# A change to a kernel

A Trainium2 kernel in raw Bass. Each change is traced through the code before it is run; then its result is given, and at the end why.

## The inputs

From the reference program:

~~~python
kernel_name = 'mk_macaron_d2_jaxref_r8_595ff7'
~~~

The reference program's inputs, by name, type and shape:

~~~text
L0_attn_x: float32 [4, 1024, 128]
L0_attn_Wq: float32 [128, 128]
L0_attn_Wk: float32 [128, 128]
L0_attn_Wv: float32 [128, 128]
L0_attn_Wo: float32 [128, 128]
L0_attn_norm_w: float32 [128]
L0_ffn_Wg: float32 [128, 8]
L0_ffn_W1: float32 [8, 128, 256]
L0_ffn_W2: float32 [8, 256, 128]
L1_attn_key_in: float32 [256, 4, 128]
L1_attn_value_in: float32 [256, 4, 128]
L1_attn_ln_g: float32 [128]
L1_attn_ln_b: float32 [128]
L1_attn_Wu: float32 [256, 128]
L1_attn_bu: float32 [256]
L1_attn_Wv: float32 [256, 128]
L1_attn_bv: float32 [256]
L1_attn_Wb: float32 [128, 128]
L1_attn_bb: float32 [128]
L1_attn_qqw: float32 [128]
L1_attn_qqb: float32 [128]
L1_attn_qkw: float32 [128]
L1_attn_qkb: float32 [128]
L1_attn_lqw: float32 [128]
L1_attn_lqb: float32 [128]
L1_attn_lkw: float32 [128]
L1_attn_lkb: float32 [128]
L1_attn_Wo: float32 [128, 256]
L1_attn_bo: float32 [128]
L1_attn_w_rel: float32 [127]
L1_ffn_Wr: float32 [8, 128]
L1_ffn_W1: float32 [8, 128, 512]
L1_ffn_b1: float32 [8, 512]
L1_ffn_W2: float32 [8, 512, 128]
L1_ffn_b2: float32 [8, 128]
~~~

## The kernel

This version passes the check below. Parts that the changes do not touch are left out, as marked.

~~~python
from contextlib import ExitStack
import concourse.bass as bass
from concourse import mybir
F32 = mybir.dt.float32
BF16 = mybir.dt.bfloat16
F16 = mybir.dt.float16
I32 = mybir.dt.int32
ALU = mybir.AluOpType
ACT = mybir.ActivationFunctionType
AX = mybir.AxisListType.X
ds = bass.ds
P = 128
# ... lines 13 to 23 left out
def program(nc, d, out):
# ... lines 25 to 36 left out
    with ctx:
# ... lines 38 to 126 left out
        BODY = 8
        AHEAD = 4
        YRING = 4
# ... lines 130 to 311 left out
        def ln_scalar(act, s, after=None):
# ... lines 313 to 356 left out
        gathered = [sem(f"gathered{k}") for k in range(BODY)]
# ... lines 358 to 363 left out
        GATHERED, YSTORED, BROUGHT = [[0] for k in range(BODY)], [[0] for r in range(YRING)], [0]
# ... lines 365 to 368 left out
        for name, k in (("moe0", 1), ("moe2", 1), ("moe3", 2), ("moe6", 2)):
# ... lines 370 to 375 left out
            for i in range(BODY):
                mine = [t for t in range(PAIRS[k]) if t % BODY == i]
                GATHERED[i].append(GATHERED[i][-1] + sum(16 * tiles_of(k, t) for t in mine if k == 2))
# ... lines 379 to 393 left out
        def moe(stage, ln, index, FC, w1, w2, wr, bias, top2, order, lg=None):
# ... lines 395 to 403 left out
            s.update(ln=ln, FC=FC, w1=w1, w2=w2, wr=wr, bias=bias, top2=top2, index=index, order=order, K=K, tiles=n)
            s["xdram"], s["ydram"] = xdram[stage], ydram[stage]
            s["layer"] = index
# ... lines 407 to 419 left out
        def moe_tensor(pe, s, weights=(), biases=False):
# ... lines 421 to 424 left out
            if biases:
# ... lines 426 to 471 left out
            def turn(t, c, k, js=(0, 1)):
# ... lines 473 to 475 left out
                else:
                    pe.wait_ge(gathered[k % BODY], GATHERED[k % BODY][s["index"]] + 32 * (c + k // BODY) + 16 * len(js))
# ... lines 478 to 598 left out
        def moe_vector(dve, s, early=None):
# ... lines 600 to 778 left out
            def finish(t, c, k):
                dve.wait_ge(*s.at("down", t + 1 + RINGS["down"]))
                turns = BODY // YRING * c + k // YRING
                if K == 1:
                    dve.wait_ge(scattered[k % YRING], SCATTERED[k % YRING][s["index"]] + 32 * turns)
                else:
                    dve.wait_ge(ystored[k % YRING], YSTORED[k % YRING][s["index"]] + 16 * turns)
# ... lines 786 to 808 left out
        def combine(dve, s, quad, next_stats):
            K, tiles = s["K"], s["order"][QUAD * quad:QUAD * (quad + 1)]
            gates = [small[:, 3, :], small[:, 4, :]]
            for k in range(K):
                for i, t in enumerate(tiles):
# ... lines 814 to 816 left out
                    else:
                        dve.wait_ge(brought[at % TOK], BROUGHT[s["index"]] + 16 * (at // TOK + 1))
# ... lines 819 to 847 left out
        def slots_sync(sp, s):
# ... lines 849 to 855 left out
            for r in range(YRING):
                sp.wait_ge(scattered[r], SCATTERED[r][s["index"] + 1])
# ... lines 858 to 880 left out
        def moe_pool(pool, s, meanwhile=None):
            if s["ln"] is not None:
                pool.wait_ge(*s.at("xrow", 16 * B))
            else:
                for i in range(2):
                    pool.wait_ge(l6[f"xrow{i}"], 16 * (NJ // 2))
            pool.wait_ge(*s.at("idx", 1))
            for t in range(s["pairs"]):
                if t >= AHEAD:
                    pool.wait_ge(*s.at("turned", t - AHEAD + 1))
                for j in range(tiles_of(s["K"], t)):
                    tile = 2 * t + j
                    nc.gpsimd.indirect_dma_start(
                        out=s["xs"][:, 2 * (t % BODY) + j], out_offset=None, in_=s["xdram"],
                        in_offset=bass.IndirectOffsetOnAxis(ap=token[:, tile:tile + 1], axis=0))\
                        .then_inc(gathered[t % BODY], 16)
            if meanwhile is not None:
                meanwhile(pool)
            for r in range(YRING):
                pool.wait_ge(ystored[r], YSTORED[r][s["index"] + 1])
        def slots_pool(pool, s, meanwhile=None):
# ... lines 902 to 917 left out
            for r in range(YRING):
                pool.wait_ge(scattered[r], SCATTERED[r][s["index"] + 1])
# ... lines 920 to 1120 left out
                    cur = ga["S"][:, i % 2] if i > 0 else ga["zero"]
                    dve.wait_ge(gl["update"], n + 1)
                    dve.wait_ge(gl["state"], n + 1)
                    nc.vector.tensor_tensor(ga["tmp"][:, i % 2], cur, bank[5][:, 0:P], ALU.subtract).then_inc(gl["dve"], 1)
                    dve.wait_ge(gl["dve"], n + 1)
                    dve.wait_ge(gl["st2"], n + 2)
                    nc.vector.tensor_scalar(ga["S"][:, (i + 1) % 2], ga["tmp"][:, i % 2], e2, e1, ALU.mult, ALU.mult)\
                        .then_inc(gl["state"], 1)
                for i in range(CH + 1):
                    if i < CH:
                        mask(i)
                    if i >= 1:
                        state(i - 1)
                    if i == CH or (last and i >= 4):
                        continue
                    half, k = 2 * b + 1 + i // 4, (1 + i // 4) % 2
                    if i % 4 == 0:
                        products(half, k, CH * b + i + 1)
                    elif i % 4 == 1:
                        inverses(half, k)
            products(0, 0, 1)
            inverses(0, 0)
            with dve.Fori(0, B - 1) as b:
                batch(b, False)
            batch(B - 1, True)
            ms, rs = nwt[:, S_VAL, :], nwt[:, S_RS, :]
            n = 0
            def done(ins):
                nonlocal n
                n += 1
                ins.then_inc(gl["rs"], 1)
                dve.wait_ge(gl["rs"], n)
            dve.wait_ge(gl["ycopied"], NT + 1)
            done(nc.vector.tensor_scalar(ms, ga["ss"][:], 1.0 / P, 1e-6, ALU.mult, ALU.add))
            newton(done, ms, *(nwt[:, i, :] for i in (S_T, S_Y, S_B)), rs)
            for g, (a, b) in enumerate(next_ln["groups"]):
                for t in range(a, b):
                    nc.vector.scalar_tensor_tensor(x[:, t, :], gy[:, t, :], rs[:, t:t + 1], x[:, t, :], ALU.mult, ALU.add)\
                        .then_inc(gl["add"], 1)
                for t in range(a, b):
                    dve.wait_ge(gl["add"], t + 1)
                    ln_stats(next_ln, [t])
                ln_moments(dve, next_ln, g)
        NJ = L // P
        au = sems("gau", "stat", "chain", "scal", "norm", "moved", "turned", "copied", "high", "low", "b", "bs", "uvp", "uv",
                  "qkp", "qkc", "dve", "z", "zt", "ztc", "o", "add", "rb", "sel", "rows")
        l6 = sems("logits6", "stat", "scal", "norm", "turned", "copied", "lg", "lgc", "hl", "xrow0", "xrow1")
        uv = arena[:, 0:4096].rearrange("p (k n f) -> p k n f", k=2, n=B)
        qk = arena[:, 4096:6144].rearrange("p (k n f) -> p k n f", k=2, n=B)
        bs = arena[:, 6144:7168].rearrange("p (k f) -> p k f", k=2)
        z = arena[:, 7168:9216].rearrange("p (k n f) -> p k n f", k=2, n=B)
        zT = arena[:, 9216:10240].rearrange("p (n c f) -> p n c f", n=B, c=2)
        junk = arena[:, 10240:11520].rearrange("p (a f) -> p a f", a=10)
        kern = sb("kern", [P, 4, 10])
        OFF = [0, 1, 3, 6]
        LAST = NJ - 1
        by_step = lambda ap: ap.rearrange("p (n j f) -> p j n f", n=B, f=P)
        x_step = x[:].rearrange("p (n j) f -> p j n f", n=B)
        step_tiles = lambda j: [NJ * n + j for n in range(B)]
        def gau_pool(pool):
            pool.wait_ge(ld["gau"], LD_GAU)
            for n in range(B):
                for i in range(2):
                    nc.gpsimd.tensor_scalar(rotqk[:, n, P * i:P * i + P], rot[:, n, :], cols[:, 3 + i:4 + i], 0.0,
                                            ALU.mult, ALU.add).then_inc(pr["gau"], 1)
                nc.gpsimd.tensor_copy(bias10[:, OFF[n]:OFF[n] + n + 1], wrel[:, 3 - n:4]).then_inc(pr["gau"], 1)
            nc.gpsimd.tensor_copy(wuvh[:], wuv).then_inc(pr["gau"], 1)
            pool.wait_ge(pr["gau"], 13)
            nc.gpsimd.tensor_tensor(wuvl[:], wuv, wuvh[:], ALU.subtract).then_inc(pr["gau"], 1)
        def gau_select(pool):
            nc.gpsimd.memset(rot_sel, 0.0).then_inc(au["sel"], 1)
            pool.wait_ge(au["sel"], 1)
            for i in range(2):
                nc.gpsimd.tensor_copy(rot_sel[:, i].rearrange("p (q f) -> p q f", q=3)[:, :, 0],
                                      cols[:, 5 + i:6 + i].to_broadcast([P, 3])).then_inc(au["sel"], 1)
        def gau_rows(pool):
            n = 0
            def done(ins):
                nonlocal n
                n += 1
                ins.then_inc(au["rows"], 1)
                pool.wait_ge(au["rows"], n)
            pool.wait_ge(au["rb"], 3)
            done(nc.gpsimd.tensor_copy(rot_hi, rot_f))
            done(nc.gpsimd.tensor_copy(rot_rows[0:32], rot_hi[0:32]))
            done(nc.gpsimd.tensor_tensor(rot_f, rot_f, rot_hi, ALU.subtract))
            done(nc.gpsimd.tensor_copy(rot_hi, rot_f))
            done(nc.gpsimd.tensor_copy(rot_rows[32:64], rot_hi[32:64]))
            done(nc.gpsimd.tensor_tensor(rot_f, rot_f, rot_hi, ALU.subtract))
            done(nc.gpsimd.tensor_copy(rot_rows[64:BR], rot_f[64:BR]))
        GAU_ROWS = 7
        def gau_bias(pe):
            pe.wait_ge(au["sel"], 3)
            for n in range(B):
                for i in range(2):
                    last = nc.tensor.matmul(bank[2 + n // 2][0:BR, 256 * (n % 2) + P * i:256 * (n % 2) + P * i + P],
                                            rot_sel[:, i, :], rot[:, n, :], start=True, stop=True)
            last.then_inc(au["rb"], 1)
        def gau_scalar_bias(act):
            act.wait_ge(au["rb"], 1)
            for i in range(2):
                nc.scalar.activation(rot_f[:, NMAX * i:NMAX * (i + 1)], bank[2 + i][0:BR, :], ACT.Copy).then_inc(au["rb"], 1)
        def rows6_pool(pool, j):
            x6 = xn[:].rearrange("p (n j) f -> p j n f", n=B)[:, j]
            pool.wait_ge(l6["norm"], B * (j + 1))
            if j >= 2:
                pool.wait_ge(l6[f"xrow{j % 2}"], 16 * (j // 2))
            nc.gpsimd.tensor_copy(x6hl[:, j % 2, :, 0:P], x6).then_inc(l6["hl"], 1)
            pool.wait_ge(l6["hl"], 2 * j + 1)
            nc.gpsimd.tensor_tensor(x6hl[:, j % 2, :, P:2 * P], x6, x6hl[:, j % 2, :, 0:P], ALU.subtract)\
                .then_inc(l6["hl"], 1)
        def gau_rows_pool(pool, s):
            for j in range(NJ):
                moe_bring(pool, s, j)
                if j >= 7:
                    rows6_pool(pool, j - 7)
            for j in range(NJ - 7, NJ):
                rows6_pool(pool, j)
        def rows6_sync(sp, s):
            for j in range(NJ):
                sp.wait_ge(l6["hl"], 2 * j + 2)
                sp.dma_start(s["xdram"].rearrange("(n j p) c -> j p n c", n=B, p=P)[j], x6hl[:, j % 2])\
                    .then_inc(l6[f"xrow{j % 2}"], 16)
        def gau_tensor(pe, router):
            pe.wait_ge(au["rows"], GAU_ROWS)
            def base(j):
                pe.wait_ge(au["copied"], j + 1)
                pe.wait_ge(au["high"], j + 1)
                if j >= 4:
                    pe.wait_ge(l6["lgc"], j - 3)
                nc.tensor.matmul(bank[0][:], wbT[:], by_step(xnT)[:, j], start=True, stop=True).then_inc(au["b"], 1)
            def values(j):
                pe.wait_ge(au["low"], j + 1)
                for n in range(B):
                    at = B * j + n
                    ps = bank[1 + n % 2][:]
                    tok = slice(P * j + L * n, P * j + L * n + P)
                    if at >= 2:
                        pe.wait_ge(au["uv"], at - 1)
                    nc.tensor.matmul(ps, ones_bf[0:BR, 0:P], uvrows[:], start=True, stop=False)
                    nc.tensor.matmul(ps, xh[:, tok], wuvh[:], start=False, stop=False)
                    nc.tensor.matmul(ps, xl[:, tok], wuvh[:], start=False, stop=False)
                    nc.tensor.matmul(ps, xh[:, tok], wuvl[:], start=False, stop=True).then_inc(au["uvp"], 1)
            def turn(j):
                pe.wait_ge(au["norm"], B * (j + 1))
                if j >= 1:
                    pe.wait_ge(au["bs"], j)
                for n in range(B):
                    last = nc.tensor.transpose(bank[0][:, P * n:P * n + P], x2n[:, j % 2, n], ident)
                last.then_inc(au["turned"], 1)
            def heads(j):
                pe.wait_ge(au["bs"], j + 1)
                for n in range(B):
                    if n % 2 == 0 and j >= 1:
                        pe.wait_ge(au["qkc"], 2 * (j - 1) + n // 2 + 1)
                    ps = bank[3 + n // 2][:, 256 * (n % 2):256 * (n % 2) + 256]
                    nc.tensor.matmul(ps, ones_bf[0:BR, 0:P], rot_rows[:, 2 * P * n:2 * P * (n + 1)], start=True, stop=False)
                    last = nc.tensor.matmul(ps, bs[:, j % 2, P * n:P * n + P], rotqk[:, n, :], start=False, stop=True)
                    if n % 2:
                        last.then_inc(au["qkp"], 1)
            def turn_z(j):
                pe.wait_ge(au["z"], j + 1)
                if j >= 1:
                    pe.wait_ge(au["ztc"], j)
                for n in range(B):
                    for c in range(2):
# ... lines 1287 to 1543 left out
                if moving:
                    step(S_RS)
                if mixing:
                    mixed_so_far()
                    term(2, 2)
                if moving:
                    moments_so_far()
                    moved(nc.vector.tensor_tensor(one(S_NB), one(S_NEG), one(S_RS), ALU.mult))
                    moved(nc.vector.tensor_tensor(one(S_NB + 1), one(S_NEG), one(S_RS + 1), ALU.mult))
                    moved(nc.vector.tensor_scalar(one(0), one(S_RS), 1.0, None, ALU.add))
                if mixing:
                    mixed(term(2, 3))
                if moving:
                    moments_so_far()
                    if five is not None:
                        nc.vector.memset(credit[:, 16:17], 0.0).then_inc(au["scal"], 1)
                    if six is not None:
                        nc.vector.memset(credit[:, 17:18], 0.0).then_inc(l6["scal"], 1)
                if mixing:
                    mixed_so_far()
                    mixed(term(3, 3))
                    mixed_so_far()
                    nc.vector.tensor_tensor(z[:, par], z[:, par], uv[:, par, :, EH:2 * EH], ALU.mult).then_inc(au["z"], 1)
                    dve.wait_ge(au["z"], j + 1)
            for j in range(-3, NJ + 1):
                five = j + 3 if j + 3 < NJ else None
                six = j - 1 if 0 <= j - 1 < NJ else None
                if five is not None:
                    combine(dve, s, five, stats5)
                if six is not None:
                    add(six)
                scales_and_heads(five, six, j + 1)
        W0 = dict(FC=FC0, w1=(w1h0, w1l0), w2=(w2h0, w2l0), wr=wr0[:], bias=False, top2=False)
        W1 = dict(FC=FC1, w1=(w1h1, w1l1), w2=(w2h1, w2l1), wr=wr1[:], bias=True, top2=True)
        in_order = list(range(NT))
        by_steps = [t for j in range(NJ) for t in step_tiles(j)]
        ln0 = layernorm(x, xn, [GROUP] * B, [(loaded[b], 16) for b in range(B)])
        moe0 = moe("moe0", ln0, 0, **W0, order=in_order)
        ln1 = layernorm(x, xn, [8, 24], halves=True)
        ln2 = layernorm(x, xn, [8, 8, 16])
        moe2 = moe("moe2", ln2, 1, **W0, order=in_order)
        ln3 = layernorm(x, xn, [8, 24])
        moe3 = moe("moe3", ln3, 2, **W1, order=by_steps)
        moe6 = moe("moe6", None, 3, **W1, order=in_order, lg=lg_row)
        moe6["ready"] = [(l6["lgc"], NJ)]
        stored = sem("stored")
        @block.sync
        def _(sp):
            load_sync(sp)
            fill_sync(sp, ln0)
            load_w2(sp)
            slots_sync(sp, moe0)
            slots_sync(sp, moe2)
            moe_rows_sync(sp, moe3)
            moe_sync(sp, moe3)
            rows6_sync(sp, moe6)
            moe_sync(sp, moe6)
            HALF_B = GROUP // 2
            for g in range(2 * B):
                sp.wait_ge(*moe6.at("comb", HALF_B * (g + 1)))
                sp.dma_start(out[g // 2].rearrange("(a p) n -> p a n", p=P)[:, HALF_B * (g % 2):HALF_B * (g % 2 + 1)],
                             x[:, HALF_B * g:HALF_B * (g + 1)]).then_inc(stored, 16)
            sp.wait_ge(stored, 16 * 2 * B)
        @block.gpsimd
        def _(pool):
            nc.gpsimd.memset(ones_bf[:], 1.0).then_inc(pr["pool"], 1)
            nc.gpsimd.memset(ones_f[:], 1.0).then_inc(pr["pool"], 1)
            nc.gpsimd.memset(eps[:], 0.5).then_inc(pr["pool"], 1)
            pool.wait_ge(ld["consts"], 32)
            nc.gpsimd.tensor_copy(ident_bf[:], ident).then_inc(pr["pool"], 1)
            pool.wait_ge(ld["w0"], LD_W0)
            pool.wait_ge(ld["w2"], 16 * E)
            nc.gpsimd.tensor_copy(w1h0[:], st_w1_0).then_inc(pr["w0h"], 1)
            nc.gpsimd.tensor_copy(w2h0[:], st_w2_0).then_inc(pr["w0h"], 1)
            pool.wait_ge(pr["w0h"], 2)
            nc.gpsimd.tensor_tensor(w1l0[:], st_w1_0, w1h0[:], ALU.subtract).then_inc(pr["w0l"], 1)
            nc.gpsimd.tensor_tensor(w2l0[:], st_w2_0, w2h0[:], ALU.subtract).then_inc(pr["w0l"], 1)
            slots_pool(pool, moe0, gau_pool)
            gla_pool(pool)
            rows_pool(pool)
# ... lines 1624 to 1631 stand in the diff
        @block.vector
        def _(dve):
            gla_credits(dve)
            for b in range(B):
                dve.wait_ge(loaded[b], 16)
                ln_stats(ln0, range(GROUP * b, GROUP * (b + 1)))
                ln_moments(dve, ln0, b)
            moe_vector(dve, moe0, split_low)
            combine_all(dve, moe0, ln1)
            dve.wait_ge(pr["gau"], 14)
            gla_vector(dve, ln2)
            dve.wait_ge(pr["rows"], ROWS_DONE)
            moe_vector(dve, moe2)
            combine_all(dve, moe2, ln3)
            moe_vector(dve, moe3)
            gau_vector(dve, moe3)
            moe_vector(dve, moe6)
            combine_all(dve, moe6)
        @block.scalar
        def _(act):
            act.wait_ge(pr["pool"], 4)
            ln_scalar(act, ln0)
            moe_scalar(act, moe0, split_high)
            warm(act, ACT.Silu)
            ln_scalar(act, ln1, gla_queries_scalar(act))
            gla_scalar(act, ln1)
            ln_scalar(act, ln2)
            moe_scalar(act, moe2)
            ln_scalar(act, ln3)
            gau_scalar_bias(act)
            moe_scalar(act, moe3)
            act.wait_ge(ld["gau"], LD_GAU)
            gau_scalar(act)
            moe_scalar(act, moe6)
        @block.tensor
        def _(pe):
            pe.wait_ge(ld["consts"], 32)
            moe_tensor(pe, moe0, [(pr["w0l"], 2)])
            ln_tensor(pe, ln1, gla_queries(pe, ln1))
            gla_tensor(pe, ln1)
            moe_tensor(pe, moe2)
# ... lines 1673 to 1679 stand in the diff
    import numpy as np
    import concourse.bacc as bacc
    from concourse.bass_utils import run_bass_kernel_spmd as run
    a = {k: np.asarray(v) for k, v in inputs.items()}
    c = np.ascontiguousarray
    f = np.float32
    k = np.arange(P)
    consts = np.zeros((P, C_END), f)
    consts[:, C_IDENT:C_IDENT + P] = np.eye(P, dtype=f)
    consts[:, C_NEGMASK:C_NEGMASK + P] = -(k[:, None] <= k[None, :]).astype(f)
    bits = lambda m, v=0x3f80: np.where(m, v, 0).astype(np.uint16)
    consts[:, C_STRICT:C_STRICT + P // 2] = bits(k[:, None] < k[None, :]).view(f)
    consts[:, C_BACK:C_BACK + P // 2] = bits(k[:, None] >= k[None, :], 0xbf80).view(f)
    consts[:, C_SAMEEXP:C_SAMEEXP + P // 2] = bits(k[:, None] % E == k[None, :] % E).view(f)
    consts[:, C_RANK:C_RANK + E] = (E - np.arange(E)).astype(f)[None]
    consts[:, C_RESET:C_RESET + 256] = (np.arange(256) % 32 != 0).astype(f)[None]
    consts[:, C_ROW] = k + a['L0_attn_x'].shape[0] * a['L0_attn_x'].shape[1] // 2 + 1
    half = P // 2
    inv = (f(10000.0) ** (-np.arange(half, dtype=f) / f(half))).astype(f)
    rot = np.zeros((P, 4, P), f)
    i = np.arange(half)
    for n in range(4):
        ang = (f(n) * inv).astype(f)
        s, co = np.sin(ang).astype(f), np.cos(ang).astype(f)
        rot[i, n, i] = co
        rot[i + half, n, i] = -s
        rot[i + half, n, i + half] = co
        rot[i, n, i + half] = s
    T = a['L0_attn_x'].shape[0] * a['L0_attn_x'].shape[1]
    NT = T // P
    PART = NT // 2
    tokens = P * np.arange(NT)[None] + k[:, None] - T // 2
    iotas = np.concatenate([np.broadcast_to(np.repeat(k, PART), (P, P * PART)), tokens, tokens + (tokens >= 0)], 1)
    iotas = np.ascontiguousarray(iotas.astype(np.float16)).view(np.uint16)
    uv = np.concatenate([a['L1_attn_bv'], a['L1_attn_bu']])
    tail = np.concatenate([a['L1_attn_bo'], uv])
    brows = np.concatenate([a['L1_ffn_b2'], np.zeros((E, tail.shape[0]), f)], 1)
    brows[0, -tail.shape[0]:] = tail
    b1T = a['L1_ffn_b1'].reshape(E, -1, P).transpose(2, 0, 1).reshape(P, -1)
    selector = np.zeros((3, 32, E, P), np.uint16)
    for e in range(E):
        selector[:, e, e] = 0x3f80
    selector = selector.reshape(96, E * P)
    centre = a['L1_attn_w_rel'].shape[0] // 2
    arrays = {
        "x": a['L0_attn_x'], "consts": consts, "wg": a['L0_ffn_Wg'], "w1_0": a['L0_ffn_W1'], "w2_0": a['L0_ffn_W2'],
        "wqT": a['L0_attn_Wq'].T, "wkT": a['L0_attn_Wk'].T, "wvT": a['L0_attn_Wv'].T, "woT": a['L0_attn_Wo'].T,
        "norm_w": a['L0_attn_norm_w'][:, None],
        "w1_1": a['L1_ffn_W1'], "w2_1": a['L1_ffn_W2'], "wrT": a['L1_ffn_Wr'].T,
        "brows": brows, "b1T": b1T, "selector": selector,
        "iotas": iotas, "starts": np.stack([2 * P * np.arange(NT + E), 8 ** (np.arange(NT + E) % 8), P * np.arange(NT + E)]).astype(f)[None],
        "wvT1": a['L1_attn_Wv'].T, "wuT": a['L1_attn_Wu'].T, "wbT": a['L1_attn_Wb'].T,
        "cols": np.stack([a['L1_attn_' + n] for n in ('ln_g', 'ln_b', 'bb', 'qqw', 'qkw', 'qqb', 'qkb')], 1),
        "rot": rot, "wo1": a['L1_attn_Wo'].T.reshape(2, P, P).transpose(1, 0, 2),
        "wrel": a['L1_attn_w_rel'][centre - 3:centre + 1],
    }
    nc = bacc.Bacc("TRN2", target_bir_lowering=False, num_devices=1)
    feed, d = {}, {}
    for name, v in arrays.items():
        v = c(v)
        feed[f"in_{name}"] = v
        d[name] = nc.dram_tensor(f"in_{name}", v.shape, mybir.dt.from_np(v.dtype), kind="ExternalInput").ap()
    shape = arrays["x"].shape
    out = nc.dram_tensor("out_x", shape, F32, kind="ExternalOutput").ap()
    program(nc, d, out)
    return run(nc, [feed], core_ids=[0]).results[0]["out_x"]
~~~

## The check

Each version is built for the chip and then run in the instruction-level simulator with its race detector on. The run must end, and the outputs must be finite and agree with the reference within bounds. A version can fail by a data race, a semaphore race, a deadlock, NaN or inf, wrong values, a read of memory that it has not written, or a refusal by the build. The simulator fills memory that was never written with NaN and refuses most reads of bytes that still belong to an earlier tile.

## Change 1, to the kernel above

~~~diff
--- before.py
+++ after.py
@@ -1624,8 +1624,7 @@
             slots_pool(pool, moe2)
             gau_select(pool)
             moe_rows_pool(pool, moe3)
-            gau_rows(pool)
-            moe_pool(pool, moe3)
+            moe_pool(pool, moe3, gau_rows)
             gau_rows_pool(pool, moe3)
             moe_pool(pool, moe6)
             moe_bring_all(pool, moe6)
@@ -1673,7 +1672,7 @@
             pe.wait_ge(pr["w1l"], 2 * PIECES)
             pe.wait_ge(ld["w1"], LD_W1)
             pe.wait_ge(pr["rows"], ROWS_DONE)
-            moe_tensor(pe, moe3, biases=True)
+            moe_tensor(pe, moe3, [(au["rb"], 3)], biases=True)
             gau_tensor(pe, wr1[:])
             moe_tensor(pe, moe6)
 def kernel(**inputs):
~~~

### Trace

1. Diff by hunk.
 - Hunk 1 (Pool): `gau_rows(pool)` leaves its place before `moe_pool(pool, moe3)` and becomes its `meanwhile` argument. Touched: `rot_f`, `rot_hi`, `rot_rows`, semaphores `au["rb"]` and `au["rows"]`.
 - Hunk 2 (PE): `moe_tensor(pe, moe3, biases=True)` gains `weights=[(au["rb"], 3)]`. Touched: `au["rb"]`, banks 2 and 3.

2. Where does the callback run? `moe_pool` issues every gather in `for t in range(s["pairs"])`, then `if meanwhile is not None: meanwhile(pool)`, then waits on `ystored[r]`. For t = 0..3 no `turned` wait occurs. At t = 4 it needs `turned` at 1, at t = 5 it needs 2, and at the last t it needs t-3. So the seven row instructions start once nearly all pairs are turned. The signature takes one callable of `pool`, and `gau_rows(pool)` fits.

3. Semaphore `rb`: `gau_bias` ends in `last.then_inc(au["rb"], 1)`, giving 1. ACT waits for 1, then its two activations add 1 each, giving 2 and 3. Only 3 meets `pe.wait_ge(au["rb"], 3)` and the Pool wait. Nothing clears it in the printed lines, and the two waits share one final total, so no other increment can meet them early.

4. What did the old order supply? Previously Pool waited for `rb` 3 before the first gather, and PE's `turn` waits on `gathered[k % BODY]`. A turn therefore followed ACT's reads of banks 2 and 3. After the move, gathers no longer carry that order. `gau_bias` writes `bank[2 + n // 2][0:BR, ...]` for n = 0..3, so banks 2 and 3 are at stake. The PSUM page of the Trainium skill says different engines touching one bank and quadrant at once raise a collision, so some order between ACT's reads and PE's reuse matters. The new PE wait for 3 gives it directly: both activations have completed before whatever PE issues behind that wait.

5. Can the PE wait close a cycle? If it stood ahead of the call to `gau_bias` on PE, `rb` would never reach 1. No printed line in `@block.tensor` calls `gau_bias`: `moe_tensor(pe, moe2)` is followed by three waits and then moe3. The call must be inside omitted code, most plausibly under `if biases:`. The line that consumes `weights` is omitted too. For moe0 the same argument is `pr["w0l"]`, a prerequisite for expert weights, which fits a wait placed late. The position is not decided by a printed line.

6. Could Pool be part of a cycle? `rb` 1 needs `au["sel"]` 3, which `gau_select` gives before `moe_rows_pool` and before gathers. ACT runs `gau_scalar_bias` before `moe_scalar(act, moe3)`. Neither needs `au["rows"]`. Pool waiting on `turned` needs PE, and PE past the wait needs nothing from `gau_rows`. `gau_rows` then finds `rb` at 3 and finishes, and `ystored` follows without it. The chain has no return edge to `gau_rows`.

7. Count and consumer of the rows: `done` increments `au["rows"]` seven times and waits on 1..7, so each read of `rot_hi` or `rot_f` follows its writer even across Q7 cores. `GAU_ROWS = 7`, and `gau_tensor` waits on it before `heads` reads `rot_rows`. PE reaches that point after moe3, while Pool produces it within moe3; nothing in the callback depends on `gau_tensor`.

8. Are the seven operations' operands still intact late in moe3? `rot_f` is written by ACT, then read by Pool; `rot_hi` is scratch. Formerly all were done before the first gather, so a shared address with moe3's ring would have been safe and now would collide. The declarations are left out. In the printed lines, `xs` receives the gathers and no printed moe3 instruction names `rot_f`, `rot_hi` or `rot_rows`. The arena views `uv`, `qk`, `bs`, `z` and `zT` do not name them either. An alias is possible but not shown.

9. Operands: the Pool instructions are unchanged SBUF copies and subtractions, with no PSUM operand, so legality does not change. Later Pool work, `gau_rows_pool`, still follows the callback in program order and waits on its own semaphores.

10. Weighing: the riskiest access is PE's reuse of banks 2 and 3 after ACT's evacuation, closed by the new `(au["rb"], 3)` wait. Unresolved are shared scratch for `rot_f` (a race) and the place of the `weights` wait (a deadlock), both on omitted lines. The printed counts and orders close, so the forecast is a pass with moderate confidence.

Verdict before the run: it passes the check (chance of passing: 60 in 100).

### Result

The version failed with a data race.

~~~text
RaceCondition: Serialization hazard (Pool instruction with Q7 core 2 reading SBUF partitions 32-47 then Pool instruction with Q7 core 0 reading SBUF partitions 32-47): the earlier instruction completes at semaphore $126 >= 160 and engine Pool has only waited for $126 >= 128 when the current instruction issues; two Q7 cores both reading, or both writing, the same 16 SBUF partitions at the same time can corrupt data and hang the Pool engine (seen on trn2 hardware). Make the Pool engine wait for the earlier instruction's completion before it issues the current one.
Earlier instruction:
I-1233 :  PL DMACopy out=[dt.bfloat16@turned_set+1792:[[16384, 128], [1, 256]]] in=[dt.bfloat16@xrows_moe3_set:[[256, 4096], [1, 256]], dt.int32@token_set+71:[[78, 128], [1, 1]], R[Pool_last_index_1231]] queue=qPoolDynamic mode=Copy oob_is_err=True cce_op=AluOpType.bypass single_packet=False ant_dge_precooked=False  update:S[gathered3]+=16
Current instruction:
I-1264 :  PL TensorCopy wait:S[gau_rows]>=4 out=[dt.bfloat16@w2l0_set+66560:[[2048, 32], [1, 1024]]] in=[dt.bfloat16@w2l0_set+65536:[[2048, 32], [1, 1024]]]  update:S[gau_rows]++1
~~~

## Trying a fix

The current instruction waits for `gau_rows` at 4, so it is the fifth: `rot_rows[32:64]` copied from `rot_hi[32:64]`. Its operand starts at partition 32, where a compute instruction counts core 0; the gather reads partitions 32-47 with core 2. That gather has token column 71, hence t = 35, j = 1, on `gathered3`. Pairs 3, 11, 19, 27 and 35 bring 5 * 32 = 160. The last pair waits only for `turned` 32, which covers t = 31, so Pool knows of 128. Moving `gau_rows` behind the gathers set this off. Completion of every gather is needed before the callback; the `done` waits order only the row instructions. Waiting in `moe_pool` at each `GATHERED` total covers all four open pairs and the seventh instruction, which starts at partition 64.

~~~diff
--- before.py
+++ after.py
@@ -896,4 +896,6 @@
                         .then_inc(gathered[t % BODY], 16)
             if meanwhile is not None:
+                for i in range(BODY):
+                    pool.wait_ge(gathered[i], GATHERED[i][s["index"] + 1])
                 meanwhile(pool)
             for r in range(YRING):
~~~

For moe3 the index is 2, so entry 3 of each `GATHERED` list is the total after its gathers, 160 for `gathered3`. All gathers are already issued when Pool waits and need nothing from the callback, so no cycle arises. Increments of moe6 come after these waits in Pool order. The remaining risk is a second fault hidden by the first, such as moe3 still using bytes shared with `rot_rows` or `rot_hi` in `w2l0_set`. Chance of passing: 84 in 100.

The patched version passed the check.

The run confirms that waiting for moe3's gathers before the callback cures the fault, though it was not run on a chip. "The last pair waits only for `turned` 32" guesses at a left-out pair count: 32 is pair 35's wait, and the 78 columns of `token` suggest 39 pairs, the last of which waits for 35. That leaves pairs 35 to 38 open, and the 128 for `gathered3` stands. "Completion of every gather is needed before the callback" is stricter than the rule: the gathers must be complete only before the fifth row instruction, the first whose operands start off partition 0. Given up is the overlap of the last gathers with `gau_rows`, even for row instructions starting at partition 0; the callback's place is kept.

## Why change 1 failed

The deciding rule comes from the message: two Q7 cores must not both read, or both write, the same 16 partitions at once. In the passing kernel `gau_rows` stood before `moe_pool(pool, moe3)`, and its `done` waits finished all seven instructions before the first gather of moe3. The message reports the hazard as one seen on trn2 hardware.

The trace in hindsight. Step 9 stopped short: "The Pool instructions are unchanged SBUF copies and subtractions" is true of the instructions but not of what is in flight beside them. It judged operand legality and looked only at later Pool work, not at the gathers now outstanding in front of the copies. Step 2 had the facts, the wait at t-3, but did not conclude that four pairs can stay in flight. Step 7 applied the Q7 rule only inside the `done` chain. Step 10 was then false in saying that "The printed counts and orders close": the order between the last gathers and the row copies on Pool was open, and it was missing from the list of unresolved risks. The slices `rot_hi[32:64]` and `rot_f[64:BR]`, starting off partition 0, and the absence of any `gathered` wait in `moe_pool` were printed.

The GPSIMD page of the Trainium skill warns that consecutive Pool instructions are no barrier between cores; the message names a further hazard between cores, two reads or two writes of the same partitions.

The deadlock question of step 5 and the shared-scratch question of step 8 are both answered for this check: the patched version keeps the weights argument and the callback, and passes. The message does show the row tiles lying in `w2l0_set`, but that is not the pair reported.

To carry over. When Pool compute is moved behind indirect gathers, count which gathers Pool has actually waited for, and check any operand it reads that starts off partition 0, since its Q7 cores then read partitions that other cores of a pending gather may be reading too.
